# A change to a kernel

A Trainium2 kernel in Tile for eight cores. Each change is traced through the code before it is run; then its result is given, and at the end why.

## The inputs

From the reference program:

~~~python
kernel_name = 'mk_seq_preln_d1_jaxref_r4_521079'
_drawn_inputs = setup_float32
def setup_float32(seed: int=0):
    np.random.seed(seed)
    _w = jnp.asarray
    def _L0_attn_setup():
        import jax, jax.numpy as jnp
        import numpy as np
        import math
        HIDDEN = 256
        HEADS = 16
        HEAD_DIM = HIDDEN // HEADS
        MAX_POS = 512
        BATCH = 2
        SEQ = 512
        key = jax.random.key(0)
        ks = jax.random.split(key, 8)
        s = 0.02
        return {'hidden_states': jax.random.normal(ks[0], (BATCH, SEQ, HIDDEN), jnp.float32), 'Wq': jax.random.normal(ks[1], (HIDDEN, HIDDEN), jnp.float32) * s, 'bq': jnp.zeros((HIDDEN,), jnp.float32), 'Wk': jax.random.normal(ks[2], (HIDDEN, HIDDEN), jnp.float32) * s, 'bk': jnp.zeros((HIDDEN,), jnp.float32), 'Wv': jax.random.normal(ks[3], (HIDDEN, HIDDEN), jnp.float32) * s, 'bv': jnp.zeros((HIDDEN,), jnp.float32), 'dist_emb': jax.random.normal(ks[4], (2 * MAX_POS - 1, HEAD_DIM), jnp.float32) * s}
    _L0_attn_in = _L0_attn_setup()
    def _L0_ffn_setup():
        import jax, jax.numpy as jnp
        import numpy as np
        TOP_K = 2
        key = jax.random.key(0)
        ks = jax.random.split(key, 7)
        B, L, D, H, E, S = (2, 512, 256, 128, 16, 512)
        s = lambda fan_in: (1.0 / np.sqrt(fan_in)).astype(np.float32)
        return {'x': jax.random.normal(ks[0], (B, L, D), jnp.float32), 'gate_w': jax.random.normal(ks[1], (E, D), jnp.float32) * s(D), 'w1': jax.random.normal(ks[2], (E, H, D), jnp.float32) * s(D), 'w2': jax.random.normal(ks[3], (E, D, H), jnp.float32) * s(H), 'sfc1': jax.random.normal(ks[4], (S, D), jnp.float32) * s(D), 'sfc2': jax.random.normal(ks[5], (S, D), jnp.float32) * s(D), 'sfc3': jax.random.normal(ks[6], (D, S), jnp.float32) * s(S)}
    _L0_ffn_in = _L0_ffn_setup()
    _d = {'L0_attn_hidden_states': _L0_attn_in['hidden_states'], 'L0_attn_Wq': _L0_attn_in['Wq'], 'L0_attn_bq': _L0_attn_in['bq'], 'L0_attn_Wk': _L0_attn_in['Wk'], 'L0_attn_bk': _L0_attn_in['bk'], 'L0_attn_Wv': _L0_attn_in['Wv'], 'L0_attn_bv': _L0_attn_in['bv'], 'L0_attn_dist_emb': _L0_attn_in['dist_emb'], 'L0_ffn_gate_w': _L0_ffn_in['gate_w'], 'L0_ffn_w1': _L0_ffn_in['w1'], 'L0_ffn_w2': _L0_ffn_in['w2'], 'L0_ffn_sfc1': _L0_ffn_in['sfc1'], 'L0_ffn_sfc2': _L0_ffn_in['sfc2'], 'L0_ffn_sfc3': _L0_ffn_in['sfc3']}
    _x0 = _d['L0_attn_hidden_states']
    _d['L0_attn_hidden_states'] = jax.random.normal(jax.random.fold_in(jax.random.key(0), 1), (8, 1024, 256), dtype=_x0.dtype)
    del _x0
    return _d
def setup_float32(seed=0):
    import zlib
    import numpy as np
    out = dict(_drawn_inputs(seed))
    spreads = {'L0_attn_bq': (0.0, 0.8), 'L0_attn_bk': (0.0, 0.8), 'L0_attn_bv': (0.0, 0.1)}
    factors = {'L0_attn_Wq': 3.877, 'L0_attn_Wk': 3.768, 'L0_attn_dist_emb': 8.0}
    for name, (base, spread) in spreads.items():
        noise = np.random.default_rng([zlib.crc32(name.encode()), seed]).standard_normal(out[name].shape)
        drawn = base * np.exp(spread * noise) if base else spread * noise
        out[name] = jnp.asarray(drawn.astype(out[name].dtype))
    for name, factor in factors.items():
        out[name] = (out[name] * factor).astype(out[name].dtype)
    return out
def setup_inputs():
    return {k: jnp.asarray(v).astype(jnp.bfloat16) for k, v in setup_float32(0).items()}
~~~

## The kernel

This version passes the check below.

~~~python
import concourse.bass as bass
from concourse import mybir
BF = mybir.dt.bfloat16
F32 = mybir.dt.float32
F16 = mybir.dt.float16
A = mybir.AluOpType
AF = mybir.ActivationFunctionType
EPS = 1e-5
def input_shard_spec():
    return {"L0_attn_hidden_states": (("core_a", "core_b", "hbm"), None, None)}
def affine_band(nc, t, n, width, pattern_step):
    nc.gpsimd.memset(t, 1.0)
    nc.gpsimd.affine_select(out=t, in_=t, compare_op=A.is_ge, fill=0.0, base=0,
                            pattern=[[-width, n]], channel_multiplier=1)
    nc.gpsimd.affine_select(out=t, in_=t, compare_op=A.is_ge, fill=0.0, base=width - 1,
                            pattern=[[width, n]], channel_multiplier=-1)
def layernorm(nc, pool, dst, src, n):
    st = pool.tile([128, n, 6], F32, name="ln_st")
    mv = pool.tile([128, n, 2], F32, name="ln_mv")
    rs = pool.tile([128, n], F32, name="ln_rs")
    for i in range(n):
        nc.vector.bn_stats(st[:, i, :], src[:, i, :])
        nc.vector.bn_aggr(mv[:, i, :], st[:, i, :])
    ve = pool.tile([128, 2, n], F32, name="ln_ve")
    nc.gpsimd.memset(ve[:, 1, :], -0.5)
    nc.vector.tensor_scalar(ve[:, 0, :], mv[:, :, 1], EPS, None, op0=A.add)
    nc.gpsimd.tensor_tensor(rs[:], ve[:, 0, :], ve[:, 1, :], op=A.pow)
    for i in range(n):
        nc.vector.tensor_scalar(dst[:, i, :], src[:, i, :], mv[:, i, 0:1], rs[:, i:i + 1],
                                op0=A.subtract, op1=A.mult)
KE_MAX = 60.0
SUM_MIN = 1e-3
SUM_MAX = 1e26
def guarded_attention(tc, ident, mask, T1, T2, KM1, QTr, QT, KT, V, x_d, x2):
    nc = tc.nc
    def mm(o, l, r, start=True, stop=True):
        nc.tensor.matmul(o, l, r, start=start, stop=stop, skip_group_check=True)
    with tc.sbuf_pool(name="ga", bufs=1) as wp, tc.psum_pool(name="gps", bufs=1) as ps:
        with tc.For_i(0, 8) as i:
            qr = wp.tile([128, 16, 16], BF, name="qr")
            nc.vector.tensor_copy(qr[:], QTr[:, bass.ds(i * 16, 16), :])
            qt = wp.tile([128, 2, 128], BF, name="qt")
            nc.vector.tensor_copy(qt[:], QT[:, :, bass.ds(i * 128, 128)])
            t2 = wp.tile([128, 1144], BF, name="t2")
            nc.vector.tensor_copy(t2[:], T2[:, bass.ds(i * 128, 1144)])
            t1 = wp.tile([128, 1144], BF, name="t1")
            nc.vector.tensor_copy(t1[:], T1[:, bass.ds(896 - i * 128, 1144)])
            a = wp.tile([128, 16, 8, 16], BF, name="ga_q1")
            b = wp.tile([128, 2, 8, 128], BF, name="ga_q2")
            for j in range(8):
                nc.vector.tensor_scalar(a[:, :, j, :], qr[:], mask[:, j:j + 1], None, op0=A.mult)
                nc.vector.tensor_scalar(b[:, :, j, :], qt[:], mask[:, j:j + 1], None, op0=A.mult)
            sc = wp.tile([128, 8, 16, 128], F32, name="sc")
            for kb in range(8):
                for g in range(4):
                    kt = ps.tile([128, 4, 128], F32, name="gkt", bufs=2)
                    for w in range(4):
                        p = 16 * kb + 4 * g + w
                        mm(kt[:, w, :], KM1[:, p, :, :].rearrange("r j h -> r (j h)"),
                           t2[:, 1016 - 8 * p:1016 - 8 * p + 128])
                    sg = wp.tile([128, 4, 128], F32, name="gsg", bufs=2)
                    nc.vector.tensor_copy(sg[:], kt[:])
                    for w in range(4):
                        pl = 4 * g + w
                        nc.sync.dma_start(out=sc[8 * pl:8 * pl + 8, kb, :, :].rearrange("k h q -> k (h q)"), in_=sg[:, w, :])
                for g in range(4):
                    st = ps.tile([128, 512], F32, name="gst", bufs=2)
                    bank = st[:].rearrange("k (h p j) -> k h p j", h=16, j=8)
                    for w in range(4):
                        pl = 4 * g + w
                        x0 = 120 - 8 * pl + 128 * kb
                        mm(bank[:, :, w, :], t1[:, x0:x0 + 128], a[:, pl, :, :].rearrange("r j h -> r h j"),
                           start=(w == 0), stop=False)
                    for c in range(2):
                        mm(st[:, c * 256:(c + 1) * 256], KT[:, c, kb * 128:(kb + 1) * 128],
                           b[:, c, :, 32 * g:32 * g + 32], start=False, stop=(c == 1))
                    s_v = sc[:, kb, :, 32 * g:32 * g + 32]
                    nc.vector.tensor_tensor(s_v, st[:].rearrange("k (h q) -> k h q", h=16), s_v, op=A.add)
            mx = wp.tile([128, 2048], F32, name="mx")
            nc.vector.tensor_tensor(mx[:], sc[:, 0, :, :].rearrange("k h q -> k (h q)"),
                                    sc[:, 1, :, :].rearrange("k h q -> k (h q)"), op=A.max)
            for kb in range(2, 8):
                nc.vector.tensor_tensor(mx[:], mx[:], sc[:, kb, :, :].rearrange("k h q -> k (h q)"), op=A.max)
            ma = wp.tile([128, 2048], BF, name="ma")
            nc.gpsimd.partition_all_reduce(ma[:], mx[:], 128, bass.bass_isa.ReduceOp.max)
            acc = ps.tile([128, 512], F32, name="gacc")
            for kb in range(8):
                s_v = sc[:, kb, :, :].rearrange("k h q -> k (h q)")
                nc.vector.tensor_tensor(s_v, s_v, ma[:], op=A.subtract)
                pr = wp.tile([128, 16, 128], BF, name="gp")
                nc.scalar.activation(pr[:].rearrange("k h q -> k (h q)"), s_v, AF.Exp)
                for h in range(16):
                    mm(acc[:, h * 17:(h + 1) * 17], pr[:, h, :], V[:, kb, h, :], start=(kb == 0 and h == 0), stop=(kb == 7))
            av = acc[:, 0:272].rearrange("q (h e) -> q h e", e=17)
            rc = wp.tile([128, 16], F32, name="grc")
            nc.vector.reciprocal(rc[:], av[:, :, 16])
            cx = wp.tile([128, 16, 16], F32, name="gcx")
            nc.vector.tensor_tensor(cx[:], av[:, :, 0:16], rc[:].unsqueeze(2).broadcast_to([128, 16, 16]), op=A.mult)
            xb = wp.tile([128, 1, 256], BF, name="gxb")
            nc.sync.dma_start(out=xb[:], in_=x_d.rearrange("(b p) c -> p b c", p=128)[:, bass.ds(i, 1), :])
            nc.vector.tensor_tensor(x2[:, bass.ds(i, 1), :].rearrange("p o c -> p (o c)"), cx[:].rearrange("q h d -> q (h d)"),
                                    xb[:].rearrange("p o c -> p (o c)"), op=A.add)
def kernel(tc, ins, outs):
    nc = tc.nc
    x_d = ins["L0_attn_hidden_states"][0]
    out_d = outs[0]
    def mm(o, l, r, start=True, stop=True):
        nc.tensor.matmul(o, l, r, start=start, stop=stop, skip_group_check=True)
    with tc.sbuf_pool(name="const", bufs=1) as cp, tc.tile_pool(name="dr", bufs=1, space=bass.MemoryType.DRAM) as dpool:
        ident = cp.tile([128, 128], BF, name="ident")
        anti = cp.tile([128, 128], BF, name="anti")
        mask = cp.tile([128, 8], F32, name="mask")
        ones = cp.tile([1, 128], BF, name="ones")
        onef = cp.tile([128, 1], F32, name="onef")
        iota = cp.tile([128, 16], F32, name="iota")
        x2 = cp.tile([128, 8, 256], F32, name="x2")
        xT = cp.tile([128, 2, 1024], BF, name="xT")
        w1T = cp.tile([128, 2, 2048], BF, name="w1T")
        w2T = cp.tile([128, 1, 4096], BF, name="w2T")
        s1T = cp.tile([128, 2, 512], BF, name="s1T")
        s2T = cp.tile([128, 2, 512], BF, name="s2T")
        s3T = cp.tile([128, 4, 256], BF, name="s3T")
        gwT = cp.tile([128, 2, 16], BF, name="gwT")
        gd = dpool.tile([16, 1024], BF, name="gd")
        class Prep:
            def __init__(self, pool, blk):
                self.pool, self.blk = pool, blk
            def t(self, shape, dt, name):
                return self.pool.tile(shape, dt, name="pr_" + name, tag="pr_" + name, bufs=2)
            def norm_a(self):
                st = self.t([128, 6], F32, "st")
                nc.vector.bn_stats(st[:], x2[:, self.blk, :])
                self.mv = self.t([128, 2], F32, "mv")
                nc.vector.bn_aggr(self.mv[:], st[:])
            def norm_b(self):
                ve = self.t([128, 2], F32, "ve")
                nc.gpsimd.memset(ve[:, 1:2], -0.5)
                nc.vector.tensor_scalar(ve[:, 0:1], self.mv[:, 1:2], EPS, None, op0=A.add)
                self.rs = self.t([128, 1], F32, "rs")
                nc.gpsimd.tensor_tensor(self.rs[:], ve[:, 0:1], ve[:, 1:2], op=A.pow)
            def norm(self):
                self.norm_a()
                self.norm_b()
            def norm2(self):
                blk, mv, rs = self.blk, self.mv, self.rs
                xn = self.t([128, 256], BF, "xn")
                nc.vector.tensor_scalar(xn[:], x2[:, blk, :], mv[:, 0:1], rs[:], op0=A.subtract, op1=A.mult)
                self.xn = xn
            def turn(self):
                blk = self.blk
                nc.sync.dma_start_transpose(out=xT[:, :, blk * 128:(blk + 1) * 128], in_=self.xn[:])
            def logits(self, dst, fresh):
                blk = self.blk
                self.lg = dst
                for c in range(2):
                    mm(dst, xT[:, c, blk * 128:(blk + 1) * 128], gwT[:, c, :], start=(fresh and c == 0), stop=(c == 1))
            def gate_steps(self):
                blk = self.blk
                lg = self.t([128, 16], F32, "lg")
                m8 = self.t([128, 8], F32, "m8")
                ix = self.t([128, 8], mybir.dt.uint32, "ix")
                xf = self.t([128, 2], F32, "xf")
                w = self.t([128, 4], F32, "w")
                g2 = self.t([128, 2, 16], F32, "g2")
                ds = self.t([128, 32], BF, "ds")
                dt = self.t([32, 128], BF, "dt")
                def a():
                    nc.gpsimd.memset(ds[:, 16:32], 0.0)
                    nc.vector.tensor_copy(lg[:], self.lg)
                    nc.vector.max(m8[:], lg[:])
                def b():
                    nc.vector.max_index(ix[:], m8[:], lg[:])
                    nc.vector.tensor_copy(xf[:], ix[:, 0:2])
                    nc.vector.tensor_tensor(w[:, 2:3], m8[:, 0:1], m8[:, 1:2], op=A.subtract)
                def c():
                    nc.scalar.activation(w[:, 3:4], w[:, 2:3], AF.Tanh, scale=0.5)
                def d():
                    nc.vector.tensor_scalar(w[:, 0:1], w[:, 3:4], 0.5, 0.5, op0=A.mult, op1=A.add)
                    nc.vector.tensor_scalar(w[:, 1:2], w[:, 3:4], -0.5, 0.5, op0=A.mult, op1=A.add)
                def e():
                    for k in range(2):
                        nc.vector.tensor_scalar(g2[:, k, :], iota[:], xf[:, k:k + 1], w[:, k:k + 1], op0=A.is_equal, op1=A.mult)
                def f():
                    nc.vector.tensor_tensor(ds[:, 0:16], g2[:, 0, :], g2[:, 1, :], op=A.add)
                def g():
                    for k in range(4):
                        nc.vector.transpose(dt[:, 32 * k:32 * k + 32], ds[32 * k:32 * k + 32, :])
                    nc.gpsimd.dma_start(out=gd[:, blk * 128:(blk + 1) * 128], in_=dt[0:16, :])
                return [a, b, c, d, e, f, g]
            def gates(self):
                for step in self.gate_steps():
                    step()
        with tc.sbuf_pool(name="att", bufs=1) as ap:
            T1 = ap.tile([128, 2048], BF, name="T1")
            T2 = ap.tile([128, 2048], BF, name="T2")
            KM1 = ap.tile([128, 128, 8, 16], BF, name="KM1")
            QTr = ap.tile([128, 128, 16], BF, name="QTr")
            QT = ap.tile([128, 2, 1024], BF, name="QT")
            KT = ap.tile([128, 2, 1024], BF, name="KT")
            V = ap.tile([128, 8, 16, 17], BF, name="V")
            KTr = ap.tile([128, 128, 16], BF, name="KTr")
            B2n = ap.tile([128, 16, 16], BF, name="B2n")
            bnd = ap.tile([128, 2], F32, name="bnd")
            okk = ap.tile([1, 1], F32, name="okk")
            den = ap.tile([128, 8, 16], F32, name="den")
            flag = ap.tile([1, 1], mybir.dt.int32, name="flag")
            with tc.sbuf_pool(name="attw", bufs=1) as wp, \
                    tc.psum_pool(name="psS", bufs=2) as psS, tc.psum_pool(name="psK", bufs=2) as psK, \
                    tc.psum_pool(name="psA", bufs=1) as psA:
                def slot(shape, name, dt=BF):
                    return wp.tile(shape, dt, name=name, tag="eKE", bufs=6)
                def bank2(shape, name, dt=F32):
                    return psS.tile(shape, dt, name=name, tag="st")
                def bank1(shape, name, k, dt=F32):
                    return psA.tile(shape, dt, name=name, tag=f"acc{k % 2}")
                WT = wp.tile([128, 3, 2, 256], BF, name="WT", tag="QM1", bufs=3)
                bias = wp.tile([1, 3, 256], BF, name="bias", tag="QM2", bufs=3)
                xx = slot([128, 2, 8, 256], "xx")
                x_sb, xn = xx[:, 0], xx[:, 1]
                for g in range(2):
                    nc.sync.dma_start(out=x_sb[:, 4 * g:4 * g + 4, :], in_=x_d.rearrange("(p j) c -> p j c", j=8)[:, 4 * g:4 * g + 4, :])
                E_d = ins["L0_attn_dist_emb"]
                nc.scalar.dma_start(out=B2n[:, 0:4, :], in_=E_d[511:1023, :].rearrange("(m p) d -> p m d", p=128))
                nc.scalar.dma_start(out=B2n[:, 4:11, :], in_=E_d[0:896, :].rearrange("(m p) d -> p m d", p=128))
                nc.scalar.dma_start(out=B2n[:, 12:16, :], in_=E_d[1022:1023, :].unsqueeze(1).broadcast_to([128, 4, 16]))
                nc.scalar.dma_start(out=B2n[:, 11, :], in_=E_d[1022:1023, :].broadcast_to([128, 16]))
                nc.scalar.dma_start(out=B2n[0:127, 11, :], in_=E_d[896:1023, :])
                bcol = wp.tile([128, 2, 2], BF, name="bcol")
                bcf = wp.tile([128, 2, 2], F32, name="bcf")
                for i in (1, 0, 2):
                    nc.gpsimd.dma_start(out=bias[:, i, :], in_=ins["L0_attn_b" + "qkv"[i]][:].unsqueeze(0))
                for i in (1, 0, 2):
                    nc.sync.dma_start_transpose(out=WT[:, i, :, :], in_=ins["L0_attn_W" + "qkv"[i]][:, :])
                for i in (0, 1):
                    nc.gpsimd.dma_start(out=bcol[:, i, :], in_=ins["L0_attn_b" + "qk"[i]][:].rearrange("(c p) -> p c", p=128))
                nc.gpsimd.memset(ident[:], 0.0)
                nc.gpsimd.affine_select(out=ident[:], in_=ident[:], compare_op=A.not_equal, fill=1.0,
                                        base=0, pattern=[[-1, 128]], channel_multiplier=1)
                nc.gpsimd.memset(anti[:], 0.0)
                nc.gpsimd.affine_select(out=anti[:], in_=anti[:], compare_op=A.not_equal, fill=1.0,
                                        base=-127, pattern=[[1, 128]], channel_multiplier=1)
                affine_band(nc, mask[:], 8, 16, 0)
                nc.vector.memset(ones[:], 1.0)
                nc.vector.memset(onef[:], 1.0)
                nc.gpsimd.iota(iota[:], pattern=[[1, 16]], base=0, channel_multiplier=0, allow_small_or_imprecise_dtypes=True)
                BB = slot([16, 2, 2048], "BB")
                def table(rev):
                    for m4 in range(4):
                        tb = bank1([16, 512], "tb", m4)
                        for i in range(4):
                            m = 4 * m4 + i
                            mm(tb[:, i * 128:(i + 1) * 128], B2n[:, 15 - m if rev else m, :], anti[:] if rev else ident[:])
                        nc.scalar.copy(BB[:, int(rev), m4 * 512:(m4 + 1) * 512], tb[:])
                    for j in range(8):
                        if rev:
                            nc.gpsimd.dma_start(out=T1[16 * j:16 * j + 16, 0:2040], in_=BB[:, 1, 8 - j:8 - j + 2040])
                        else:
                            nc.sync.dma_start(out=T2[16 * j:16 * j + 16, 0:2040], in_=BB[:, 0, 7 - j:7 - j + 2040])
                table(False)
                layernorm(nc, wp, xn, x_sb, 8)
                for i in range(2):
                    nc.vector.tensor_scalar(bcf[:, i, :], bcol[:, i, :], (1.0, 0.25)[i], None, op0=A.mult)
                xnT = slot([128, 2, 1024], "xnT")[:]
                xnTj = xnT.rearrange("h c (p j) -> h c j p", j=8)
                for c in range(2):
                    for g in range(2):
                        tp = bank1([128, 4, 128], "tp", g, BF)
                        for j in range(4):
                            nc.tensor.transpose(tp[:, j, :], xn[:, 4 * g + j, c * 128:(c + 1) * 128], ident[:])
                        if c == 0:
                            nc.vector.tensor_copy(xnTj[:, c, 4 * g:4 * g + 4, :], tp[:])
                        else:
                            nc.scalar.copy(xnTj[:, c, 4 * g:4 * g + 4, :], tp[:])
                QKn = slot([128, 2, 16, 8, 16], "QKn")
                def natural(i, gs=(0, 1)):
                    for g in gs:
                        q = bank2([128, 4, 256], "nat")
                        for j in range(4):
                            mm(q[:, j, :], ones[0:1, 0:128], bias[:, i, :], start=(j % 2 == 0), stop=False)
                            for c in range(2):
                                mm(q[:, j, :], xnTj[:, c, 4 * g + j, :], WT[:, i, c, :], start=False, stop=(c == 1))
                        dst = QKn[:, i, :, 4 * g:4 * g + 4, :]
                        src = q[:].rearrange("p j (h d) -> p h j d", d=16)
                        if g == 0:
                            nc.scalar.copy(dst, src)
                        else:
                            nc.vector.tensor_copy(dst, src)
                def byrow(i, dst):
                    for h8 in range(2):
                        tp = bank2([128, 8, 128], "tp", BF)
                        for h in range(8):
                            nc.tensor.transpose(tp[:, h, :], QKn[:, i, h8 * 8 + h, :, :].rearrange("p j d -> p (j d)"), ident[:])
                        if h8 == 0:
                            nc.scalar.copy(dst[:, :, 0:8], tp[:].rearrange("r h p -> r p h"))
                        else:
                            nc.vector.tensor_copy(dst[:, :, 8:16], tp[:].rearrange("r h p -> r p h"))
                def km_mask(k0, k1):
                    for j in range(8):
                        nc.vector.tensor_scalar(KM1[:, 16 * k0:16 * k1, j, :], KTr[:, 16 * k0:16 * k1, :], mask[:, j:j + 1], None, op0=A.mult)
                qm1, qm2 = {}, {}
                def prep_jobs(s, act=range(8)):
                    def q1(j):
                        if j == 0:
                            qm1[s] = wp.tile([128, 16, 8, 16], BF, name="QM1", tag="QM1", bufs=3)
                        nc.vector.tensor_scalar(qm1[s][:, :, j, :], QTr[:, 16 * s:16 * s + 16, :], mask[:, j:j + 1], None, op0=A.mult)
                    def q2(j):
                        if j == 0:
                            qm2[s] = wp.tile([128, 2, 8, 128], BF, name="QM2", tag="QM2", bufs=3)
                        o, i = qm2[s][:, :, j, :], QT[:, :, 128 * s:128 * s + 128]
                        if j in act:
                            nc.scalar.mul(o, i, mask[:, j:j + 1])
                        else:
                            nc.vector.tensor_scalar(o, i, mask[:, j:j + 1], None, op0=A.mult)
                    return [lambda j=j: q1(j) for j in range(8)], [lambda j=j: q2(j) for j in range(8)]
                def prep_q1(s):
                    for f in prep_jobs(s, ())[0]:
                        f()
                def prep_q2(s):
                    for f in prep_jobs(s, (0, 2, 4))[1]:
                        f()
                natural(1)
                byrow(1, KTr)
                km_mask(0, 1)
                table(True)
                def transposed(i, dst, sc, co, hf, k, q=None):
                    if q is None:
                        q = bank1([128, 512], "qt", k)[:]
                    for c in range(2):
                        mm(q, WT[:, i, c, co * 128:(co + 1) * 128], xnT[:, c, hf * 512:(hf + 1) * 512], start=(c == 0), stop=(c == 1))
                    o = dst[:, co, hf * 512:(hf + 1) * 512]
                    if k == 0:
                        nc.scalar.activation(o, q, AF.Identity, bias=bcf[:, i, co:co + 1], scale=sc)
                    else:
                        nc.vector.tensor_scalar(o, q, sc, bcf[:, i, co:co + 1], op0=A.mult, op1=A.add)
                def transposed_pair(i, dst, sc, hf):
                    q = bank2([128, 2, 512], "qt2")
                    for co in range(2):
                        transposed(i, dst, sc, co, hf, co, q[:, co, :])
                def values(kb2):
                    q = bank1([128, 2, 256], "v", kb2)
                    for kk in range(2):
                        kb = 2 * kb2 + kk
                        mm(q[:, kk, :], ones[0:1, 0:128], bias[:, 2, :], start=(kk == 0), stop=False)
                        for c in range(2):
                            mm(q[:, kk, :], xnT[:, c, kb * 128:(kb + 1) * 128], WT[:, 2, c, :], start=False, stop=(c == 1))
                    src = q[:].rearrange("p k (h d) -> p k h d", d=16)
                    if kb2 % 2 == 0:
                        nc.scalar.copy(V[:, 2 * kb2:2 * kb2 + 2, :, 0:16], src)
                    else:
                        nc.vector.tensor_copy(V[:, 2 * kb2:2 * kb2 + 2, :, 0:16], src)
                eKE = {}
                def summed(c, kb):
                    return kb % 2 == 1 and (c, kb) not in ((0, 1), (3, 7))
                def ke_half(c, kb, u, hh):
                    g = summed(c, kb)
                    dt = F16 if g else BF
                    if u == 0 and hh == 0:
                        eKE[c, kb] = slot([128, 16, 256], "eKE", dt)
                    dst = eKE[c, kb]
                    kt = psK.tile([128, 2, 256], F32, name="kt")
                    for i in range(2):
                        p = 16 * kb + 4 * u + 2 * hh + i
                        x0 = 256 * c + 1016 - 8 * p
                        mm(kt[:, i, :], KM1[:, p, :, :].rearrange("r j h -> r (j h)"), T2[:, x0:x0 + 256])
                    sg = wp.tile([128, 2, 256], dt, name="sg", tag="sg", bufs=10)
                    if g and hh == 1 and u % 2 == 1:
                        nc.scalar.copy(sg[:], kt[:])
                    elif g:
                        nc.vector.tensor_copy(sg[:], kt[:])
                    else:
                        nc.scalar.activation(sg[:], kt[:], AF.Exp)
                    for i in range(2):
                        pl = 4 * u + 2 * hh + i
                        eng = nc.sync if i % 2 == 0 else nc.gpsimd
                        eng.dma_start(out=dst[8 * pl:8 * pl + 8, :, :].rearrange("k h q -> k (h q)"), in_=sg[:, i, :])
                def ke_pair(n, hh):
                    c, m, u = units[n]
                    ke_half(c, 2 * m, u, hh)
                    ke_half(c, 2 * m + 1, u, hh)
                acc = {}
                pt = {}
                def s_unit(c, kb, u):
                    sub, ul = u // 2, u % 2
                    st = psS.tile([128, 2, 512], F32, name="st")
                    for b in range(2):
                        bank = st[:, b, :].rearrange("k (h p j) -> k h p j", h=16, j=8)
                        for pp_ in range(4):
                            pl = 8 * u + 4 * b + pp_
                            p = 32 * c + pl
                            x0 = 1016 - 8 * p + 128 * kb
                            mm(bank[:, :, pp_, :], T1[:, x0:x0 + 128],
                               qm1[2 * c + sub][:, pl - 16 * sub, :, :].rearrange("r j h -> r h j"), start=(pp_ == 0), stop=False)
                        for cc in range(2):
                            ql = 64 * u + 32 * b
                            mm(st[:, b, cc * 256:(cc + 1) * 256], KT[:, cc, kb * 128:(kb + 1) * 128],
                               qm2[2 * c + sub][:, cc, :, ql - 128 * sub:ql - 128 * sub + 32], start=False, stop=(cc == 1))
                    s_v = st[:].rearrange("k b (h q) -> k b h q", h=16)
                    def views():
                        if ul == 0:
                            pt[c, kb, sub] = wp.tile([128, 16, 128], BF, name="p", tag="p", bufs=4)
                        return (pt[c, kb, sub][:, :, 64 * ul:64 * ul + 64].rearrange("k h (b q) -> k b h q", b=2),
                                eKE[c, kb][:, :, 64 * u:64 * u + 64].rearrange("k h (b q) -> k b h q", b=2))
                    if summed(c, kb):
                        def first():
                            e_v = eKE[c, kb][:, :, 64 * u:64 * u + 64].rearrange("k h (b q) -> k b h q", b=2)
                            nc.vector.tensor_tensor(s_v, s_v, e_v, op=A.add)
                        def second():
                            p_v, e_v = views()
                            nc.scalar.activation(p_v, s_v, AF.Exp)
                    else:
                        eS = wp.tile([128, 2, 16, 32], BF, name="eS", tag="eS", bufs=2)
                        def first():
                            nc.scalar.activation(eS[:].rearrange("k b h q -> k (b h q)"), st[:].rearrange("k b n -> k (b n)"), AF.Exp)
                        def second():
                            p_v, e_v = views()
                            nc.vector.tensor_tensor(p_v, eS[:], e_v, op=A.mult)
                    return first, second
                def pv(n, c, kb, sub):
                    if kb == 0:
                        acc[c, sub] = psA.tile([128, 512], F32, name=f"acc{sub}", tag=f"acc{sub}")
                    for h in range(16):
                        mm(acc[c, sub][:, h * 17:(h + 1) * 17], pt[c, kb, sub][:, h, :], V[:, kb, h, :],
                           start=(kb == 0 and h == 0), stop=(kb == 7))
                    if kb == 7:
                        finish(n + 1, c, sub)
                later = []
                def finish(n, c, sub):
                    blk = 2 * c + sub
                    av = acc[c, sub][:, 0:272].rearrange("q (h e) -> q h e", e=17)
                    rc = wp.tile([128, 16], F32, name="rc", tag="rc", bufs=2)
                    cx = wp.tile([128, 16, 16], F32, name="cx", tag="cx", bufs=2)
                    pr = Prep(wp, blk)
                    def a():
                        nc.vector.tensor_copy(den[:, blk, :], av[:, :, 16])
                        if blk == 7:
                            check_sums()
                        nc.vector.reciprocal(rc[:], av[:, :, 16])
                    def b():
                        nc.vector.tensor_tensor(cx[:], av[:, :, 0:16], rc[:].unsqueeze(2).broadcast_to([128, 16, 16]), op=A.mult)
                    def d():
                        nc.vector.tensor_tensor(x2[:, blk, :], cx[:].rearrange("q h d -> q (h d)"), xb[blk][:], op=A.add)
                    t = 2 * n
                    steps = [(t, a), (t + 1, b), (t + 2, d)]
                    if c < 3:
                        steps += [(t + 3, pr.norm_a), (t + 4, pr.norm_b), (t + 6, pr.norm2), (t + 8, pr.turn),
                                  (t + 15, lambda: pr.logits(acc[c + 1, sub][:, 272:288], False))]
                        for k, at in enumerate((16, 17, 19, 20, 21, 22, 23)):
                            steps.append((t + at, lambda k=k: pr.gs[k]()))
                        steps.append((t + 15.5, lambda: setattr(pr, "gs", pr.gate_steps())))
                    later.extend(steps)
                def check_sums():
                    lo = wp.tile([128, 8, 16], F32, name="lo")
                    nc.vector.tensor_scalar(lo[:], den[:], SUM_MIN, None, op0=A.is_ge)
                    nc.vector.scalar_tensor_tensor(lo[:], den[:], SUM_MAX, lo[:], op0=A.is_le, op1=A.mult)
                    ok = wp.tile([128, 1], F32, name="ok")
                    nc.vector.tensor_reduce(ok[:], lo[:], axis=mybir.AxisListType.XY, op=A.min)
                    cnt = psS.tile([1, 1], F32, name="cnt", tag="st")
                    mm(cnt[:], ok[:], onef[:])
                    nc.vector.tensor_scalar(flag[:], cnt[:], okk[:], 127.5, op0=A.mult, op1=A.is_lt)
                def ke_bound(t0):
                    ab = wp.tile([128, 16, 16], F32, name="ab")
                    sse = wp.tile([128, 16], F32, name="sse")
                    sk = wp.tile([128, 3, 4], F32, name="sk")
                    mx = wp.tile([1, 2], F32, name="bmx")
                    X = mybir.AxisListType.X
                    steps = [lambda: nc.vector.scalar_tensor_tensor(ab[:], B2n[:], -1.0, B2n[:], op0=A.mult, op1=A.max),
                             lambda: nc.vector.tensor_reduce(sse[:], ab[:], axis=X, op=A.add),
                             lambda: nc.vector.tensor_reduce(bnd[:, 1:2], sse[:], axis=X, op=A.max)]
                    for g in range(4):
                        kg = KTr[:, 32 * g:32 * g + 32, :].rearrange("r p h -> r (p h)")
                        steps.append(lambda g=g, kg=kg: nc.vector.tensor_reduce(sk[:, 0, g:g + 1], kg, axis=X, op=A.max))
                        steps.append(lambda g=g, kg=kg: nc.vector.tensor_reduce(sk[:, 1, g:g + 1], kg, axis=X, op=A.min))
                    steps += [lambda: nc.vector.tensor_scalar(sk[:, 2, :], sk[:, 1, :], -1.0, None, op0=A.mult),
                              lambda: nc.vector.tensor_tensor(sk[:, 0, :], sk[:, 0, :], sk[:, 2, :], op=A.max),
                              lambda: nc.vector.tensor_reduce(bnd[:, 0:1], sk[:, 0, :], axis=X, op=A.max)]
                    for k in range(2):
                        pad = wp.tile([128, 32], F32, name="bpad", bufs=2)
                        row = wp.tile([32, 128], F32, name="brow")
                        nc.gpsimd.memset(pad[:], 0.0)
                        steps.append(lambda k=k, pad=pad: nc.vector.tensor_copy(pad[:, 0:1], bnd[:, k:k + 1]))
                        def turn(pad=pad, row=row):
                            for g in range(4):
                                nc.vector.transpose(row[:, 32 * g:32 * g + 32], pad[32 * g:32 * g + 32, :])
                        steps.append(turn)
                        steps.append(lambda k=k, row=row: nc.vector.tensor_reduce(mx[:, k:k + 1], row[0:1, :], axis=X, op=A.max))
                    steps += [lambda: nc.vector.tensor_tensor(okk[:], mx[:, 0:1], mx[:, 1:2], op=A.mult),
                              lambda: nc.vector.tensor_scalar(okk[:], okk[:], KE_MAX, None, op0=A.is_le)]
                    for k, f in enumerate(steps):
                        later.append((t0 + k // 3, f))
                units = [(c, m, u) for c in range(4) for m in range(4) for u in range(4)]
                LEAD = 6
                xb = {}
                with tc.manual_schedule(engines={mybir.EngineType.PE, mybir.EngineType.Activation, mybir.EngineType.SP, mybir.EngineType.DVE}):
                    nc.gpsimd.memset(V[:], 1.0)
                    def ke(kb, u):
                        ke_half(0, kb, u, 0)
                        ke_half(0, kb, u, 1)
                    ke(0, 0)
                    natural(0, (0,))
                    km_mask(1, 2)
                    natural(0, (1,))
                    ke(0, 1)
                    byrow(0, QTr)
                    ke(0, 2)
                    transposed(0, QT, 1.0, 0, 0, 0)
                    transposed(0, QT, 1.0, 1, 0, 1)
                    ke(0, 3)
                    prep_q1(0)
                    transposed(1, KT, 0.25, 0, 0, 0)
                    transposed(1, KT, 0.25, 1, 0, 1)
                    ke(1, 0)
                    ke(1, 1)
                    prep_q2(0)
                    values(0)
                    ke(1, 2)
                    ke(1, 3)
                    km_mask(2, 4)
                    q11, q21 = prep_jobs(1, (0, 2, 4, 6))
                    extra = {0: [lambda: values(1), lambda: values(2), *q11, *q21[:4]],
                             1: [lambda: values(3), *q21[4:], lambda: km_mask(4, 6)],
                             3: [lambda: km_mask(6, 7), lambda: transposed_pair(1, KT, 0.25, 1)], 4: [lambda: km_mask(7, 8), lambda: transposed_pair(0, QT, 1.0, 1)]
}
                    todo = iter(range(4, 64))
                    pend = []
                    wl = [(gwT[:], ins["L0_ffn_gate_w"][:, :]), (s1T[:], ins["L0_ffn_sfc1"][:, :]),
                          (s2T[:], ins["L0_ffn_sfc2"][:, :]), (s3T[:], ins["L0_ffn_sfc3"][:, :])]
                    for e in range(0, 16, 4):
                        wl.append((w1T[:, :, e * 128:(e + 4) * 128], ins["L0_ffn_w1"][e:e + 4, :, :].rearrange("e h d -> (e h) d")))
                        wl.append((w2T[:, :, e * 256:(e + 4) * 256], ins["L0_ffn_w2"][e:e + 4, :, :].rearrange("e d h -> (e d) h")))
                    def run_later(n):
                        later.sort(key=lambda e: e[0])
                        while later and later[0][0] <= n:
                            later.pop(0)[1]()
                    before = []
                    jobs1, jobs2 = [], []
                    for n, (c, m, u) in enumerate(units):
                        it = 4 * m + u
                        nk = next(todo, None)
                        more = nk is not None
                        if more:
                            ke_pair(nk, 0)
                        for f in before:
                            f()
                        run_later(2 * n + 1)
                        if c < 3 and it == 4:
                            jobs1, jobs2 = prep_jobs(2 * c + 2)
                        if c < 3 and it == 14:
                            jobs1, jobs2 = prep_jobs(2 * c + 3)
                        k1 = 2 * (it % 2) if 4 <= it < 14 else 4 * (it % 2)
                        k2 = 2 * (1 - it % 2) if 4 <= it < 14 else 3 - 2 * (it % 2)
                        for f in jobs1[:k1]:
                            f()
                        jobs1 = jobs1[k1:]
                        f1, f2 = s_unit(c, 2 * m, u)
                        if more:
                            ke_pair(nk, 1)
                        f1()
                        g1, g2 = s_unit(c, 2 * m + 1, u)
                        g1()
                        before = [g2, f2]
                        if u % 2 == 1:
                            pend += [(n + 1, c, 2 * m, u // 2), (n + 2, c, 2 * m + 1, u // 2)]
                        while pend and pend[0][0] <= n:
                            pv(n, *pend.pop(0)[1:])
                        for f in extra.get(n, []):
                            f()
                        if n in (1, 2):
                            k = next(todo)
                            ke_pair(k, 0)
                            ke_pair(k, 1)
                        for f in jobs2[:k2]:
                            f()
                        jobs2 = jobs2[k2:]
                        if it == 10:
                            for sub in range(2):
                                b = 2 * c + sub
                                xb[b] = wp.tile([128, 256], BF, name="xb", tag="xb", bufs=4)
                                nc.sync.dma_start(out=xb[b][:], in_=x_d[b * 128:(b + 1) * 128, :])
                        if n == 56:
                            ke_bound(115)
                        if n >= 8 and n % 2 == 0 and wl:
                            o, w = wl.pop(0)
                            nc.sync.dma_start_transpose(out=o, in_=w)
                    for f in before:
                        f()
                    while pend:
                        run_later(2 * n + 3)
                        pv(n, *pend.pop(0)[1:])
                    run_later(10 ** 6)
            unsafe = nc.values_load(flag[0:1, 0:1], min_val=0, max_val=1)
            with tc.If(unsafe == 1):
                guarded_attention(tc, ident, mask, T1, T2, KM1, QTr, QT, KT, V, x_d, x2)
                with tc.sbuf_pool(name="gprep", bufs=1) as gp, tc.psum_pool(name="gprep_ps", bufs=2) as gps:
                    for blk in range(6):
                        pr = Prep(gp, blk)
                        pr.norm()
                        pr.norm2()
                        pr.turn()
                        lg = gps.tile([128, 16], F32, name="glg")
                        pr.logits(lg[:], True)
                        pr.gates()
        with tc.sbuf_pool(name="ffn", bufs=1) as fp, tc.psum_pool(name="fps", bufs=1) as ps:
            pieces = [(0, 512), (512, 384), (896, 128)]
            Gs = [fp.tile([128, 16, n], BF, name=f"G{t0}") for t0, n in pieces]
            def load_gates(i):
                t0, n = pieces[i]
                for e4 in range(4):
                    nc.sync.dma_start(out=Gs[i][:, 4 * e4:4 * e4 + 4, :],
                                      in_=gd[4 * e4:4 * e4 + 4, t0:t0 + n].unsqueeze(0).broadcast_to([128, 4, n]))
            load_gates(0)
            every = [fp.tile([128, 8, n * 2], BF, name=f"every{t0}") for t0, n in pieces]
            with tc.collective(replica_groups=[list(range(8))], shared_outs=[e[:] for e in every], sems=3) as cc:
                for i, (t0, n) in enumerate(pieces):
                    nt = n // 128
                    ts = slice(t0, t0 + n)
                    G = Gs[i]
                    ys = [ps.tile([128, 2, 256], F32, name=f"y{k}", tag=f"y{k}", bufs=2 - k) for k in range((nt + 1) // 2)]
                    def down(first, last, v, w):
                        for t4 in range(nt):
                            mm(ys[t4 // 2][:, t4 % 2, :], v[:, t4 * 128:(t4 + 1) * 128], w,
                               start=(first and t4 % 2 == 0), stop=last)
                    def up(wt, s, tag, bufs):
                        a = ps.tile([128, n], F32, name=tag, tag=tag, bufs=bufs)
                        for c in range(2):
                            mm(a[:], wt[:, c, s * 128:(s + 1) * 128], xT[:, c, ts], start=(c == 0), stop=(c == 1))
                        return a
                    def silu(a):
                        u = fp.tile([128, n], BF, name="u", tag="u", bufs=4)
                        nc.scalar.activation(u[:], a[:], AF.Silu)
                        return u
                    pend = []
                    for s in range(20):
                        if i == 0 and s == 4:
                            for blk in (6, 7):
                                pr = Prep(fp, blk)
                                pr.norm()
                                pr.norm2()
                                tp = ps.tile([128, 2, 128], BF, name="tp", tag="hB")
                                for c in range(2):
                                    nc.tensor.transpose(tp[:, c, :], pr.xn[:, c * 128:(c + 1) * 128], ident[:])
                                nc.vector.tensor_copy(xT[:, :, blk * 128:(blk + 1) * 128], tp[:])
                                lg = ps.tile([128, 16], F32, name="lg", tag="hB")
                                pr.logits(lg[:], True)
                                pr.gates()
                            load_gates(1)
                            load_gates(2)
                        if s < 4:
                            u = silu(up(s1T, s, "hA", 4))
                            b = up(s2T, s, "hB", 1)
                            v = fp.tile([128, n], BF, name="v", tag="v", bufs=4)
                            nc.vector.tensor_tensor(v[:], u[:], b[:], op=A.mult)
                            w = s3T[:, s, :]
                        else:
                            e = s - 4
                            u = silu(up(w1T, e, "hA", 4))
                            v = fp.tile([128, n], BF, name="v", tag="v", bufs=4)
                            nc.vector.tensor_tensor(v[:], u[:], G[:, e, :], op=A.mult)
                            w = w2T[:, 0, e * 256:(e + 1) * 256]
                        pend.append((s == 0, s == 19, v, w))
                        if len(pend) > 2:
                            down(*pend.pop(0))
                    while pend:
                        down(*pend.pop(0))
                    yo = fp.tile([128, nt, 256], BF, name=f"yo{t0}")
                    for k in range((nt + 1) // 2):
                        b0, m = t0 // 128 + 2 * k, min(2, nt - 2 * k)
                        nc.vector.tensor_tensor(yo[:, 2 * k:2 * k + m, :], ys[k][:, 0:m, :], x2[:, b0:b0 + m, :], op=A.add)
                    inc = cc.remote_dma_broadcast_einops(every[i][:], yo[:].rearrange("p b c -> p (b c)"),
                                                         remote_sem=cc.sems[i], repeat="R p f -> S p R f")
                    cc.wait_inc(cc.sems[i], inc, acquire=[every[i][:]])
                    for r in range(8):
                        eng = nc.sync if r % 2 == 0 else nc.scalar
                        eng.dma_start(out=out_d[r, t0:t0 + n, :].rearrange("(b p) c -> p b c", p=128),
                                      in_=every[i][:, r, :].rearrange("p (b c) -> p b c", c=256))
~~~

## The check

Each version is built for the chip and then run in the instruction-level simulator with its race detector on. The run must end, and the outputs must be finite and agree with the reference within bounds. A version can fail by a data race, a semaphore race, a deadlock, NaN or inf, wrong values, a read of memory that it has not written, or a refusal by the build. The simulator fills memory that was never written with NaN and refuses most reads of bytes that still belong to an earlier tile. Tile gives a tile its slot at its first write; tiles of one tag take their slots in the order in which the code first writes them, while other ready work may be reordered; a deadlock over slots is found when the kernel is built.

## Change 1, to the kernel above

~~~diff
--- before.py
+++ after.py
@@ -321,6 +321,7 @@
                 natural(1)
                 byrow(1, KTr)
                 km_mask(0, 1)
+                natural(0)
                 table(True)
                 def transposed(i, dst, sc, co, hf, k, q=None):
                     if q is None:
@@ -460,19 +461,18 @@
                 def ke_bound(t0):
                     ab = wp.tile([128, 16, 16], F32, name="ab")
                     sse = wp.tile([128, 16], F32, name="sse")
-                    sk = wp.tile([128, 3, 4], F32, name="sk")
                     mx = wp.tile([1, 2], F32, name="bmx")
                     X = mybir.AxisListType.X
                     steps = [lambda: nc.vector.scalar_tensor_tensor(ab[:], B2n[:], -1.0, B2n[:], op0=A.mult, op1=A.max),
                              lambda: nc.vector.tensor_reduce(sse[:], ab[:], axis=X, op=A.add),
                              lambda: nc.vector.tensor_reduce(bnd[:, 1:2], sse[:], axis=X, op=A.max)]
+                    kf = KTr[:].rearrange("r p h -> r (p h)")
                     for g in range(4):
-                        kg = KTr[:, 32 * g:32 * g + 32, :].rearrange("r p h -> r (p h)")
-                        steps.append(lambda g=g, kg=kg: nc.vector.tensor_reduce(sk[:, 0, g:g + 1], kg, axis=X, op=A.max))
-                        steps.append(lambda g=g, kg=kg: nc.vector.tensor_reduce(sk[:, 1, g:g + 1], kg, axis=X, op=A.min))
-                    steps += [lambda: nc.vector.tensor_scalar(sk[:, 2, :], sk[:, 1, :], -1.0, None, op0=A.mult),
-                              lambda: nc.vector.tensor_tensor(sk[:, 0, :], sk[:, 0, :], sk[:, 2, :], op=A.max),
-                              lambda: nc.vector.tensor_reduce(bnd[:, 0:1], sk[:, 0, :], axis=X, op=A.max)]
+                        kg = kf[:, 512 * g:512 * g + 512]
+                        steps.append(lambda kg=kg: nc.vector.scalar_tensor_tensor(kg, kg, -1.0, kg, op0=A.mult, op1=A.max))
+                    for w in (1024, 512, 256, 128):
+                        steps.append(lambda w=w: nc.vector.tensor_tensor(kf[:, 0:w], kf[:, 0:w], kf[:, w:2 * w], op=A.max))
+                    steps.append(lambda: nc.vector.tensor_reduce(bnd[:, 0:1], kf[:, 0:128], axis=X, op=A.max))
                     for k in range(2):
                         pad = wp.tile([128, 32], F32, name="bpad", bufs=2)
                         row = wp.tile([32, 128], F32, name="brow")
@@ -486,7 +486,7 @@
                     steps += [lambda: nc.vector.tensor_tensor(okk[:], mx[:, 0:1], mx[:, 1:2], op=A.mult),
                               lambda: nc.vector.tensor_scalar(okk[:], okk[:], KE_MAX, None, op0=A.is_le)]
                     for k, f in enumerate(steps):
-                        later.append((t0 + k // 3, f))
+                        later.append((t0 + 4 * k, f))
                 units = [(c, m, u) for c in range(4) for m in range(4) for u in range(4)]
                 LEAD = 6
                 xb = {}
@@ -496,31 +496,33 @@
                         ke_half(0, kb, u, 0)
                         ke_half(0, kb, u, 1)
                     ke(0, 0)
-                    natural(0, (0,))
+                    byrow(0, QTr)
                     km_mask(1, 2)
-                    natural(0, (1,))
                     ke(0, 1)
-                    byrow(0, QTr)
-                    ke(0, 2)
                     transposed(0, QT, 1.0, 0, 0, 0)
                     transposed(0, QT, 1.0, 1, 0, 1)
+                    ke(0, 2)
+                    prep_q1(0)
                     ke(0, 3)
-                    prep_q1(0)
                     transposed(1, KT, 0.25, 0, 0, 0)
                     transposed(1, KT, 0.25, 1, 0, 1)
                     ke(1, 0)
+                    prep_q2(0)
                     ke(1, 1)
-                    prep_q2(0)
                     values(0)
                     ke(1, 2)
+                    km_mask(2, 4)
+                    values(1)
                     ke(1, 3)
-                    km_mask(2, 4)
+                    for n in (4, 5):
+                        ke_pair(n, 0)
+                        ke_pair(n, 1)
                     q11, q21 = prep_jobs(1, (0, 2, 4, 6))
-                    extra = {0: [lambda: values(1), lambda: values(2), *q11, *q21[:4]],
-                             1: [lambda: values(3), *q21[4:], lambda: km_mask(4, 6)],
-                             3: [lambda: km_mask(6, 7), lambda: transposed_pair(1, KT, 0.25, 1)], 4: [lambda: km_mask(7, 8), lambda: transposed_pair(0, QT, 1.0, 1)]
-}
-                    todo = iter(range(4, 64))
+                    extra = {0: [*q11, lambda: values(2), *q21[:4]],
+                             1: [*q21[4:], lambda: values(3), lambda: km_mask(4, 6)],
+                             3: [lambda: transposed_pair(1, KT, 0.25, 1), lambda: km_mask(6, 7)],
+                             4: [lambda: transposed_pair(0, QT, 1.0, 1), lambda: km_mask(7, 8)]}
+                    todo = iter(range(6, 64))
                     pend = []
                     wl = [(gwT[:], ins["L0_ffn_gate_w"][:, :]), (s1T[:], ins["L0_ffn_sfc1"][:, :]),
                           (s2T[:], ins["L0_ffn_sfc2"][:, :]), (s3T[:], ins["L0_ffn_sfc3"][:, :])]
@@ -564,10 +566,6 @@
                             pv(n, *pend.pop(0)[1:])
                         for f in extra.get(n, []):
                             f()
-                        if n in (1, 2):
-                            k = next(todo)
-                            ke_pair(k, 0)
-                            ke_pair(k, 1)
                         for f in jobs2[:k2]:
                             f()
                         jobs2 = jobs2[k2:]
@@ -576,8 +574,8 @@
                                 b = 2 * c + sub
                                 xb[b] = wp.tile([128, 256], BF, name="xb", tag="xb", bufs=4)
                                 nc.sync.dma_start(out=xb[b][:], in_=x_d[b * 128:(b + 1) * 128, :])
-                        if n == 56:
-                            ke_bound(115)
+                        if n == 9:
+                            ke_bound(23)
                         if n >= 8 and n % 2 == 0 and wl:
                             o, w = wl.pop(0)
                             nc.sync.dma_start_transpose(out=o, in_=w)
~~~

### Trace

1. The diff, hunk by hunk.
 a. `natural(0)` is added before `table(True)`. It writes `QKn[:, 0]` and uses PSUM tag `st`.
 b. `ke_bound` loses `sk`. It now takes |K| in place in `KTr` and folds by maxima of width 1024, 512, 256, 128 into `bnd[:, 0:1]`.
 c. Its steps are spaced `t0 + 4 * k` instead of `t0 + k // 3`.
 d. The prologue drops both half calls of `natural(0, …)`, moves `byrow(0, QTr)`, `prep_q1(0)`, `prep_q2(0)`, `km_mask(2, 4)` and `values(1)`, and adds units 4 and 5. Tags: `st`, `acc0`/`acc1`, `QM1`, `QM2`, `sg`, `eKE`.
 e. `extra` is reordered and `todo` starts at 6.
 f. The double `ke_pair` at n = 1, 2 goes.
 g. `ke_bound(23)` is called at n = 9 instead of `ke_bound(115)` at n = 56.

2. `natural(0)` early. It reads `ones`, `bias[:, 0]`, `xnTj` and `WT[:, 0]`, all written above it; `natural(1)` has just read the same tiles. Each `nat` tile is [128,4,256] F32, 4 KiB, two banks. `start=(j % 2 == 0)` opens each bank once; the bias matmul of odd j finds its columns' bits clear and overwrites. The tag has two slots, and each tile is released by one copy. `byrow(0, QTr)` now follows `ke(0, 0)` and reads `QKn[:, 0]`, whose two halves are written by ACT for g = 0 and DVE for g = 1, both earlier. Closed.

3. Does the prologue read anything before its write? `ke(0, u)` needs `KM1` 0..15, from `km_mask(0, 1)`. `ke(1, u)` needs 16..31, from `km_mask(1, 2)`, issued before `ke(0, 1)`. `prep_q1(0)` reads `QTr`, written by `byrow(0, QTr)`. `prep_q2(0)` reads `QT[:, :, 0:128]`, written by both hf = 0 `transposed(0, …)` calls. `units[4]` is (0,1,0): kb 2 and 3, p = 32..35 and 48..51; `km_mask(2, 4)` writes 32..63 before `ke(1, 3)`. Each read has an earlier writer under the same name.

4. The loop's feed. Now n = 0 takes unit 6, n = 1 unit 7, n = 2 unit 8, n = 3 unit 9, and n = 57 unit 63. Formerly n = 0 took 4, n = 1 took 5 and 6, n = 2 took 7 and 8, n = 3 took 9. From n = 3 on the feed is identical. Unit 8 is kb 4, 5 and needs `KM1` 64..95; `km_mask(4, 6)` runs in `extra[1]`, before the top of n = 2. Unit 12 (kb 6, 7) comes at n = 6, after `extra[3]` and `extra[4]`. In bounds and written.

5. Can the six `eKE` slots deadlock? The order of first writes is xx, BB, xnT, QKn, e(0,0), e(0,1), e(0,2), e(0,3), e(0,4), e(0,5). The new `ke_pair(4, 0)` needs slots for e(0,2) and e(0,3). xx was last read by the `xn` transposes. QKn is last read by `byrow(0, QTr)`, and BB by the table DMAs. All three releases depend only on earlier instructions. e(0,4) takes the third of these slots at n = 2. e(0,5) must wait for xnT, e(0,0) or e(0,1).

6. How many `sg` tiles pile up behind that wait? Suppose the SP and gpsimd DMAs stall at e(0,5). Unit 8 holds 1 tile in hh = 0 and 2 in hh = 1 (the e(0,4) piece queues behind): 3. Unit 9 at n = 3 adds 4: 7. `ke_pair(10, 0)` at the top of n = 4 adds 2: 9, with `bufs=10`. Next `for f in before: f()` runs the n = 3 products, the last reads of e(0,0) and e(0,1) (u = 3). Their inputs `eS` came from exps issued at n = 3, and those units' biases were all loaded by `ke(0, 3)` and `ke(1, 3)`. So the slot frees before an eleventh `sg` is wanted. The old order also put units 8, 9 and half of 10 before that point, so moving unit 8 within n = 2 leaves the count at 9. No cycle.

7. PSUM tags. `values(1)` uses `acc1` after `transposed(1, KT, 0.25, 1, 0, 1)`; `values(2)` uses `acc0` at n = 0; `values(3)` uses `acc1` at n = 1. The first `pv` entry is (2, 0, 0, 0), so `acc[0,0]` starts at n = 2, and `acc[0,1]` at n = 4. `transposed_pair` at n = 3 meets two `st` tiles already drained by exps; at n = 4 the kb = 3 tile stays open for its delayed exp, yet the kb = 2 tile is free. No stall for ever.

8. `QM1` and `QM2`. `WT` holds one `QM1` slot until `transposed_pair(0, …)` at n = 4; `qm1[2]` is first written at n = 5, since `k1 = 0` at it = 4. `bias` ends at `values(3)`, n = 1, and `qm2[2]` starts at n = 4. `qm1[1]` and `qm2[1]` are complete by n = 1 and first read at n = 2. Order inside `extra[0]` does not affect these.

9. Who else reads `KTr` once it is overwritten? Its readers are `km_mask` and `ke_bound`; `guarded_attention` takes `KM1`, `QTr`, `QT`, `KT`, and no `KTr`. The last `km_mask` is `km_mask(7, 8)` at n = 4. The first in-place step is list index 3, time 23 + 12 = 35, run at n = 17 by `run_later(2 * n + 1)`. Both are on DVE, and Tile tracks the write after the read.

10. Is the fold the same number? `scalar_tensor_tensor(kg, kg, -1.0, kg, op0=A.mult, op1=A.max)` gives max(-k, k) over four 512-wide quarters, 2048 in all = 128·16. With w = 1024 columns 0..1023 absorb 1024..2047; the last fold, w = 128, leaves 128 columns for `tensor_reduce`. Negation and maximum of BF values return exactly to BF. Output equals in0 element for element, and in1 is disjoint in the folds. The 2x_2P overlap hazard that the Trainium skill's VectorE page describes concerns partial overlap in single-source ops; `tensor_tensor` has no such mode. Both inputs start at partition 0.

11. Late binding and timing. `kg=kg` and `w=w` are bound as defaults; `kf` never changes. The steps number 3 + 4 + 4 + 1 + 6 + 2 = 20, so times run 23..99, the last at n = 49. `check_sums` runs only when block 7 finishes, after the loop's last units, so `okk` is written first. `brow` has one slot, but k = 0's `tensor_reduce` precedes k = 1's `turn`, so it is released in time. The two `bpad` memsets at n = 9 have two slots.

12. Does the reused name n do harm? `for n in (4, 5)` is overwritten by the main loop, and `ke_pair` receives n by value. Space falls by `sk`'s allocation; no tag grows.

13. Weighing: no step leaves a fault open. The riskiest new access is the in-place overwrite of `KTr`; `km_mask(7, 8)` in `extra[4]`, thirteen units earlier on the same engine, closes it. The tightest count is 9 of 10 `sg` slots, unchanged in substance. The forecast is a pass.

Verdict before the run: it passes the check (chance of passing: 88 in 100).

### Result

The version passed the check.

## Why change 1 passed

A near version read memory that it had not written, or went out of bounds:

~~~text
concourse.bass_interp.WorkerFailure: Worker process crashed during simulation: 1 (exit code 1), 2 (exit code 1), 3 (exit code 1), 4 (exit code 1), 5 (exit code 1), 6 (exit code 1), 7 (exit code 1), 8 (exit code 1)
Worker 1 raised RuntimeError: Attempt to read data for sbuf tensor KM1_119 (id: 22) accessed memory that's uninitialized
(The other workers' errors are in this exception's `raised`, and on stderr.)
~~~

From that version to this one:

~~~diff
--- before.py
+++ after.py
@@ -520,6 +520,5 @@
                     q11, q21 = prep_jobs(1, (0, 2, 4, 6))
                     extra = {0: [*q11, lambda: values(2), *q21[:4]],
-                             1: [*q21[4:], lambda: values(3), lambda: km_mask(4, 5)],
-                             2: [lambda: km_mask(5, 6)],
+                             1: [*q21[4:], lambda: values(3), lambda: km_mask(4, 6)],
                              3: [lambda: transposed_pair(1, KT, 0.25, 1), lambda: km_mask(6, 7)],
                              4: [lambda: transposed_pair(0, QT, 1.0, 1), lambda: km_mask(7, 8)]}
~~~

The most delicate place is the feed of `KM1`. With `todo = iter(range(6, 64))`, trip n takes unit n + 6, so n = 2 takes unit 8, (0, 2, 0), and calls `ke_pair(nk, 0)` at the top of the trip. That reads `KM1` at p = 64, 65 (kb 4) and p = 80, 81 (kb 5). The entries of `extra.get(n, [])` run later in the same trip, so the blocks for kb 4 and 5 must be written by the end of n = 1. `lambda: km_mask(4, 6)` in `extra[1]` writes p = 64 to 95 there.

The near version wrote only 64 to 79 at n = 1 and left `km_mask(5, 6)`, p = 80 to 95, to `extra[2]`, after that read. Its message names `KM1_119` as uninitialized; the reading matmul is likely that of kb 5 in unit 8, since the message names no instruction.

The rule, from the code and that message, is that the bytes of a tile that a matmul reads must be written by an earlier instruction in code order; Tile does not make a read wait for a write that comes later in that order. Before the change, unit 8 came from the second `next(todo)` at n = 2, after `extra[2]`, so the split would have been in time there (not run).

On a chip. No chip run of this version is shown, and a pass in the simulator leaves that open.

The trace in hindsight. The forecast was right. Step 4 decided it: it recounted the feed, put unit 8 at the top of n = 2, and quoted `km_mask(4, 6)` in `extra[1]` as the earlier writer. Recounts of steps 6, 9 and 11 hold: 9 `sg` tiles, index 3 at time 35 and n = 17, 20 steps ending at time 99 and n = 49. Step 13 ranked the `KTr` overwrite, thirteen trips after its last other reader, above the one-trip margin of step 4, which the near run shows to be the tighter place. The pass settles, for the checker, the slot doubts of steps 5 to 8. It does not settle the value of the fold in step 10, which reaches the outputs only through the threshold in `okk` and the choice of `tc.If` arm; that rests on the step's own argument.

To carry over. When a software-pipelined loop's feed is moved to an earlier point in a trip, recompute which unit each trip takes and check that every block it reads is written before that point, not merely within the same trip.
